# A change to a kernel

A Trainium2 kernel in Tile. Each change is traced through the code before it is run; then its result is given, and at the end why.

## The inputs

From the reference program:

~~~python
kernel_name = 'mk_macaron_d1_jaxref_r8_a7ddfe'
_drawn_inputs = setup_inputs
def setup_inputs(seed: int=0):
    np.random.seed(seed)
    _w = jnp.asarray
    def _L0_attn_setup():
        import jax, jax.numpy as jnp
        import numpy as np
        H = 32
        DN = 128
        DR = 64
        DV = 128
        DQ = DN + DR
        HID = 512
        NEG_INF = -1e+30
        key = jax.random.key(seed)
        k0, k1, k2, k3 = jax.random.split(key, 4)
        B, S = (4, 128)
        hidden_states = jax.random.normal(k0, (B, S, HID), dtype=jnp.float32)
        wq = jax.random.normal(k1, (HID, H * DQ), dtype=jnp.float32) * 0.02
        wkv = jax.random.normal(k2, (HID, H * (DN + DV) + DR), dtype=jnp.float32) * 0.02
        wo = jax.random.normal(k3, (H * DV, HID), dtype=jnp.float32) * 0.02
        return {'hidden_states': hidden_states, 'wq': wq, 'wkv': wkv, 'wo': wo}
    _L0_attn_in = _L0_attn_setup()
    def _L0_ffn_setup():
        import jax, jax.numpy as jnp
        import numpy as np
        BATCH, SEQ, D = (2, 256, 512)
        K, TOPK, RANK = (64, 16, 16)
        ALPHA = 32.0
        SCALING = ALPHA / RANK
        key = jax.random.key(seed)
        k1, k2, k3, k4 = jax.random.split(key, 4)
        x = jax.random.normal(k1, (BATCH, SEQ, D), dtype=jnp.float32)
        A = jax.random.normal(k2, (K, RANK, D), dtype=jnp.float32) * 0.02
        B = jax.random.normal(k3, (K, D, RANK), dtype=jnp.float32) * 0.02
        Wr = jax.random.normal(k4, (K, D), dtype=jnp.float32) * 0.02
        return {'x': x, 'A': A, 'B': B, 'Wr': Wr}
    _L0_ffn_in = _L0_ffn_setup()
    _d = {'L0_attn_hidden_states': _L0_attn_in['hidden_states'], 'L0_attn_wq': _L0_attn_in['wq'], 'L0_attn_wkv': _L0_attn_in['wkv'], 'L0_attn_wo': _L0_attn_in['wo'], 'L0_ffn_A': _L0_ffn_in['A'], 'L0_ffn_B': _L0_ffn_in['B'], 'L0_ffn_Wr': _L0_ffn_in['Wr']}
    _x0 = _d['L0_attn_hidden_states']
    _d['L0_attn_hidden_states'] = jax.random.normal(jax.random.fold_in(jax.random.key(seed), 1), (4, 256, 512), dtype=_x0.dtype)
    del _x0
    return _d
def setup_inputs(seed=0):
    import zlib
    import numpy as np
    out = dict(_drawn_inputs(seed))
    spreads = {}
    factors = {'L0_attn_wq': 4.189, 'L0_ffn_A': 2.73, 'L0_ffn_Wr': 2.896}
    for name, (base, spread) in spreads.items():
        noise = np.random.default_rng([zlib.crc32(name.encode()), seed]).standard_normal(out[name].shape)
        drawn = base * np.exp(spread * noise) if base else spread * noise
        out[name] = jnp.asarray(drawn.astype(out[name].dtype))
    for name, factor in factors.items():
        out[name] = (out[name] * factor).astype(out[name].dtype)
    return out
~~~

## The kernel

This version passes the check below.

~~~python
from contextlib import ExitStack
import concourse.bass as bass
import concourse.tile as tile
from concourse import mybir
from concourse._compat import with_exitstack
from concourse.masks import make_identity
F32 = mybir.dt.float32
AF = mybir.ActivationFunctionType
ALU = mybir.AluOpType
AX = mybir.AxisListType
P = 128
B, S, D = 4, 256, 512
N = B * S
NT = N // P
DC = D // P
H, DN, DR, DV = 32, 128, 64, 128
DQ = DN + DR
HG = 2
NG = H // HG
E, R = 64, 16
KR = E * R
KC = KR // P
SCALE = DQ ** -0.5
EPS = 1e-5
MASKED = -1e30
TAKEN = -3e38
@with_exitstack
def macaron_kernel(
    ctx: ExitStack,
    tc: tile.TileContext,
    x_in: bass.AP,
    wq: bass.AP,
    wkv: bass.AP,
    wo: bass.AP,
    a_t: bass.AP,
    b_t: bass.AP,
    wr_t: bass.AP,
    out: bass.AP,
):
    nc = tc.nc
    const = ctx.enter_context(tc.tile_pool(name="const", bufs=1))
    small = ctx.enter_context(tc.tile_pool(name="small", bufs=4))
    xscope = ctx.enter_context(ExitStack())
    xpool = xscope.enter_context(tc.tile_pool(name="xop", bufs=1))
    vpool = xscope.enter_context(tc.tile_pool(name="wv", bufs=1))
    ps_mm = ctx.enter_context(tc.tile_pool(name="ps_mm", bufs=4, space=bass.MemoryType.PSUM))
    ps_s = ctx.enter_context(tc.tile_pool(name="ps_s", bufs=2, space=bass.MemoryType.PSUM))
    ps_t = ctx.enter_context(tc.tile_pool(name="ps_t", bufs=2, space=bass.MemoryType.PSUM))
    x = const.tile([P, NT, D], F32, tag="x", name="x")
    def load_x(ts):
        for t in ts:
            nc.sync.dma_start(x[:, t, :], x_in[t * P : (t + 1) * P, :])
    load_x((0, 1))
    wr_sb = const.tile([P, DC, E], F32, tag="wr", name="wr_sb")
    nc.sync.dma_start(wr_sb, wr_t.rearrange("(c p) e -> p c e", p=P))
    ident = const.tile([P, P], F32, tag="ident", name="ident")
    make_identity(nc, ident)
    eps = const.tile([P, 1], F32, tag="eps", name="eps")
    nc.gpsimd.memset(eps, EPS)
    warm = const.tile([P, 1], F32, tag="warm", name="warm")
    nc.scalar.activation(warm, eps, AF.Sqrt)
    mask = const.tile([P, 3, P], F32, tag="mask", name="mask")
    nc.gpsimd.memset(mask, 0.0)
    for blk in (0, 2):
        nc.gpsimd.affine_select(
            out=mask[:, blk, :],
            in_=mask[:, blk, :],
            compare_op=ALU.is_ge,
            fill=MASKED,
            base=0,
            pattern=[[-1, P]],
            channel_multiplier=1,
        )
    mask_f = mask.rearrange("p b k -> p (b k)")
    def norm_stats(ts, name):
        n = len(ts)
        mv = small.tile([P, n, 2], F32, tag="mv", name=f"mv_{name}")
        for j, t in enumerate(ts):
            st = small.tile([P, nc.vector.BN_STATS_DIM], F32, tag="st", name=f"st_{name}_{t}")
            nc.vector.bn_stats(out=st, in_=x[:, t, :])
            nc.vector.bn_aggr(out=mv[:, j, :], in_=st)
        std = small.tile([P, n], F32, tag="std", name=f"std_{name}")
        nc.scalar.activation(std, mv[:, :, 1], AF.Sqrt, bias=eps)
        rstd = small.tile([P, n], F32, tag="rstd", name=f"rstd_{name}")
        nc.vector.reciprocal(rstd, std)
        return [(mv[:, j, 0:1], rstd[:, j : j + 1]) for j in range(n)]
    def norm_transposed(pool, t, stat, dst, name):
        mean, rstd = stat
        xn = pool.tile([P, D], F32, tag="xn", name=f"xn_{name}_{t}")
        nc.vector.tensor_scalar(xn, x[:, t, :], mean, rstd, ALU.subtract, ALU.mult)
        pt = ps_t.tile([P, DC, P], F32, tag="pt", name=f"ptx_{name}_{t}")
        for c in range(DC):
            nc.tensor.transpose(pt[:, c, :], xn[:, c * P : (c + 1) * P], ident)
        nc.scalar.copy(dst, pt if dst.ndim == 3 else pt.rearrange("p (o c) k -> p o c k", o=2))
    STEPS = (
        ("M1", 0, True, 0),
        ("M2", 2, True, 5),
        ("M6", 0, False, 2),
        ("M5", 1, True, 1),
        ("M7", 0, False, 4),
        ("M3", 1, False, 3),
        ("M4", 0, False, 6),
    )
    def left_sums(eng, s, a11, a12, a21, a22):
        s3 = s[3] if len(s) > 3 else a21
        eng.tensor_tensor(s[0], a21, a22, ALU.add)
        eng.tensor_tensor(s[1], s[0], a11, ALU.subtract)
        eng.tensor_tensor(s[2], a12, s[1], ALU.subtract)
        eng.tensor_tensor(s3, a11, a21, ALU.subtract)
        return {"M1": a11, "M2": a12, "M3": s[2], "M4": a22, "M5": s[0], "M6": s[1], "M7": s3}
    def right_sums(eng, t, b11, b12, b21, b22):
        eng.tensor_tensor(t[1], b22, b12, ALU.subtract)
        eng.tensor_tensor(b12, b12, b11, ALU.subtract)
        eng.tensor_tensor(t[0], b22, b12, ALU.subtract)
        eng.tensor_tensor(t[2], b21, t[0], ALU.subtract)
        return {"M1": b11, "M2": b21, "M3": b22, "M4": t[2], "M5": b12, "M6": t[0], "M7": t[1]}
    def seven(product, read, name):
        banks = {}
        for m, b, first, r in STEPS:
            if first:
                banks[b] = ps_mm.tile([P, 512], F32, tag="mm", name=f"{name}_{b}")
            product(m, banks[b], first)
            read(r, banks[b])
            yield
    def take(steps, n):
        for _ in range(n):
            next(steps, None)
    READS = ((0, 0, 0), (1, 1, 0), (0, 1, 0), (0, 1, 1), (1, 1, 1), (0, 0, 1), (1, 0, 0))
    LAST = (3, 4, 5, 6)
    def load_experts(scope, name, side, eng, between=None):
        pool = scope.enter_context(
            tc.tile_pool(name=f"{name}_w", bufs=1, side=side, reuse_waits="tile")
        )
        a_sb = pool.tile([P, DC, KR], F32, tag="a", name=f"a_{name}")
        a_v = a_t.rearrange("(c p) k -> p c k", p=P)
        at = pool.tile([P, 3, 2, 512], F32, tag="at", name=f"at_{name}")
        b_sb = pool.tile([P, KC, D], F32, tag="b", name=f"b_{name}")
        b_v = b_t.rearrange("(c p) d -> p c d", p=P)
        def a_block(k, n):
            return slice(2 * k, 2 * k + 2), slice(512 * n, 512 * n + 512)
        def b_block(k, n):
            return slice(4 * k, 4 * k + 4), slice(256 * n, 256 * n + 256)
        order = ((0, 0), (0, 1), (1, 1), (1, 0))
        for kn in order:
            c, e = a_block(*kn)
            nc.sync.dma_start(a_sb[:, c, e], a_v[:, c, e])
        if between is not None:
            between()
        for k in range(2):
            c = slice(4 * k, 4 * k + 4)
            nc.sync.dma_start(b_sb[:, c, :], b_v[:, c, :])
        bt = pool.tile([P, 3, 4, 256], F32, tag="bt", name=f"bt_{name}")
        every = [(k, n) for k in range(2) for n in range(2)]
        a_of = [a_sb[(slice(None), *a_block(*kn))] for kn in every]
        b_of = [b_sb[(slice(None), *b_block(*kn))] for kn in every]
        return (
            right_sums(eng, [at[:, i] for i in range(3)], *a_of),
            lambda: right_sums(nc.gpsimd, [bt[:, i] for i in range(3)], *b_of),
        )
    def ffn(name, pairs, a_right, b_sums, after):
        with ExitStack() as scope:
            work = scope.enter_context(
                tc.tile_pool(name=f"{name}_work", bufs=2, side="right", reuse_waits="tile")
            )
            def gates(n, ps):
                sc = work.tile([P, E], F32, tag="sc", name=f"sc_{n}")
                nc.vector.tensor_copy(sc, ps)
                top = work.tile([P, 8], F32, tag="top", name=f"top_{n}")
                nc.vector.max(out=top, in_=sc)
                left = work.tile([P, E], F32, tag="left", name=f"left_{n}")
                nc.vector.match_replace(
                    out=left, in_to_replace=top, in_values=sc, imm_value=TAKEN
                )
                top2 = work.tile([P, 8], F32, tag="top2", name=f"top2_{n}")
                nc.vector.max(out=top2, in_=left)
                left2 = work.tile([P, E], F32, tag="left2", name=f"left2_{n}")
                nc.vector.match_replace(
                    out=left2, in_to_replace=top2, in_values=left, imm_value=TAKEN
                )
                nmax = work.tile([P, 1], F32, tag="nmax", name=f"nmax_{n}")
                nc.vector.tensor_scalar_mul(nmax, top[:, 0:1], -1.0)
                ex = work.tile([P, E], F32, tag="ex", name=f"ex_{n}")
                nc.scalar.activation(ex, sc, AF.Exp, bias=nmax)
                gate = work.tile([P, E], F32, tag="gate", name=f"gate_{n}", bufs=4)
                den = work.tile([P, 1], F32, tag="den", name=f"den_{n}")
                nc.vector.scalar_tensor_tensor(
                    gate, left2, TAKEN, ex, ALU.is_equal, ALU.mult, accum_out=den
                )
                rden = work.tile([P, 1], F32, tag="rden", name=f"rden_{n}")
                nc.vector.reciprocal(rden, den)
                nc.vector.tensor_scalar_mul(gate, gate, rden)
                return gate
            def prepare(pair):
                n = f"{name}_{pair[0]}"
                stats = norm_stats(pair, n)
                xt = work.tile([P, 2, DC, P], F32, tag="fxT", name=f"fxT_{n}")
                for i, t in enumerate(pair):
                    norm_transposed(work, t, stats[i], xt[:, i], name)
                xs = work.tile([P, 4, 2, P], F32, tag="fxs", name=f"fxs_{n}")
                left = left_sums(
                    nc.vector,
                    [xs[:, i] for i in range(4)],
                    xt[:, 0, 0:2],
                    xt[:, 0, 2:4],
                    xt[:, 1, 0:2],
                    xt[:, 1, 2:4],
                )
                gate = []
                for i, t in enumerate(pair):
                    ps = ps_s.tile([P, 512], F32, tag="s", name=f"pr_{name}_{t}")
                    for c in range(DC):
                        nc.tensor.matmul(
                            ps[:, :E],
                            lhsT=xt[:, i, c, :],
                            rhs=wr_sb[:, c, :],
                            start=(c == 0),
                            stop=(c == DC - 1),
                        )
                    gate.append(gates(f"{name}_{t}", ps[:, :E]))
                return left, gate
            def hidden(pair, left, hgs):
                n = f"{name}_{pair[0]}"
                hg = hgs[pair] = work.tile([P, 2, KR], F32, tag="hg", name=f"hg_{n}")
                def product(m, ps, first):
                    for c in range(2):
                        nc.tensor.matmul(
                            ps,
                            lhsT=left[m][:, c, :],
                            rhs=a_right[m][:, c, :],
                            start=first and c == 0,
                            stop=c == 1,
                            skip_group_check=True,
                        )
                def read(r, ps):
                    i, j, adds = READS[r]
                    to = hg[:, i, j * 512 : (j + 1) * 512]
                    if adds:
                        nc.vector.tensor_tensor(to, to, ps, ALU.add)
                    else:
                        nc.scalar.copy(to, ps)
                yield from seven(product, read, f"ph_{n}")
            def gated(hg, gate):
                ek = E // 2
                for j in range(2):
                    for i in range(2):
                        to = hg[:, i, j * 512 : (j + 1) * 512].rearrange("p (e r) -> p e r", r=R)
                        nc.gpsimd.tensor_tensor(
                            to,
                            to,
                            gate[i][:, j * ek : (j + 1) * ek].unsqueeze(2).to_broadcast([P, ek, R]),
                            ALU.mult,
                        )
            def turned(pair, hg):
                n = f"{name}_{pair[0]}"
                hgT = work.tile([P, 2, KC, P], F32, tag="hgT", name=f"hgT_{n}")
                for j in range(2):
                    for i in range(2):
                        pt = ps_t.tile([P, 4, P], F32, tag="pt", name=f"pth_{n}_{i}_{j}")
                        for c in range(4):
                            cc = j * 4 + c
                            nc.tensor.transpose(pt[:, c, :], hg[:, i, cc * P : (cc + 1) * P], ident)
                        nc.scalar.copy(hgT[:, i, j * 4 : j * 4 + 4, :], pt)
                hs = work.tile([P, 3, 4, P], F32, tag="hs", name=f"hs_{n}")
                return left_sums(
                    nc.vector,
                    [hs[:, i] for i in range(3)],
                    hgT[:, 0, 0:4],
                    hgT[:, 0, 4:8],
                    hgT[:, 1, 0:4],
                    hgT[:, 1, 4:8],
                )
            def back(pair, left, b_right):
                n = f"{name}_{pair[0]}"
                def product(m, ps, first):
                    for c in range(4):
                        nc.tensor.matmul(
                            ps[:, 0:256],
                            lhsT=left[m][:, c, :],
                            rhs=b_right[m][:, c, :],
                            start=first and c == 0,
                            stop=c == 3,
                            skip_group_check=True,
                        )
                def read(r, ps):
                    i, j, _ = READS[r]
                    to = x[:, pair[i], j * 256 : (j + 1) * 256]
                    nc.vector.tensor_tensor(to, to, ps[:, 0:256], ALU.add)
                for _ in seven(product, read, f"po_{n}"):
                    pass
            n = len(pairs)
            hgs, ready = {}, {0: prepare(pairs[0])}
            b_right = None
            for u in range(n + 1):
                hid = hidden(pairs[u], ready[u][0], hgs) if u < n else iter(())
                take(hid, 4)
                if u + 1 < n:
                    ready[u + 1] = prepare(pairs[u + 1])
                if b_right is None:
                    b_right = b_sums()
                if u > 1:
                    after(work, pairs[u - 2])
                if u > 0:
                    left = turned(pairs[u - 1], hgs[pairs[u - 1]])
                take(hid, 3)
                if u < n:
                    gated(hgs[pairs[u]], ready[u][1])
                if u > 0:
                    back(pairs[u - 1], left, b_right)
            after(work, pairs[n - 1])
    wq_v = wq.rearrange("(c p) (h e) -> p c h e", p=P, e=DQ)
    wk_v = wkv[:, : H * DN].rearrange("(c p) (h e) -> p c h e", p=P, e=DN)
    wv_v = wkv[:, H * DN : H * (DN + DV)].rearrange("(c p) (h e) -> p c h e", p=P, e=DV)
    wo_v = wo.rearrange("(h p) d -> p h d", p=P)
    OUTER = {"M1": 0, "M2": 1, "M7": 2, "M4": 3, "M5": 4, "M6": 5, "M3": 6}
    INNER = {"M1": 0, "M2": 1, "M4": 3, "M5": 4, "M6": 5, "M3": 6, "M7": 7}
    xop = xpool.tile([P, 7, 8, S], F32, tag="xop", name="xop")
    def inner_sums(lo, hi):
        o = slice(lo, hi)
        left_sums(nc.vector, [xop[:, o, i] for i in range(4, 8)], *(xop[:, o, i] for i in range(4)))
    def norm_pair(work, pair):
        half, a = divmod(pair[0] // 2, 2)
        sl = slice(2 * a, 2 * a + 2)
        for i, (t, st) in enumerate(zip(pair, norm_stats(pair, f"a{pair[0]}"))):
            dst = xop[:, 2 * half : 2 * half + 2, sl, i * P : (i + 1) * P]
            norm_transposed(work, t, st, dst, "a")
        if half:
            left_sums(
                nc.vector, [xop[:, 4 + i, sl] for i in range(3)], *(xop[:, i, sl] for i in range(4))
            )
        elif a:
            inner_sums(0, 2)
    raw, rights, outs = {}, {}, {}
    def load(kind, p):
        if p >= NG:
            return
        pool = opool if kind == "o" else vpool
        w = pool.tile([P, HG, 512], F32, tag="w", name=f"w{kind}_{p}", bufs=2 if kind == "o" else 1)
        if kind == "o":
            nc.sync.dma_start(w, wo_v[:, p * HG : (p + 1) * HG, :])
        else:
            for j in range(HG):
                nc.sync.dma_start(
                    w[:, j, :].rearrange("p (c e) -> p c e", c=DC), wv_v[:, :, p * HG + j]
                )
        raw[kind, p] = w
    def sums_of(kind, p):
        if p >= NG:
            return
        w = raw[kind, p]
        pool = opool if kind == "o" else vpool
        t = pool.tile([P, 3, 256], F32, tag="t", name=f"t{kind}_{p}", bufs=2 if kind == "o" else 1)
        if kind == "o":
            b = [w[:, k, n * 256 : (n + 1) * 256] for k in range(2) for n in range(2)]
        else:
            b = [w[:, n, k * 256 : (k + 1) * 256] for k in range(2) for n in range(2)]
        rights[kind, p] = right_sums(nc.gpsimd, [t[:, i, :] for i in range(3)], *b)
    def load_qk(p, eng):
        if p >= NG:
            return
        w = {
            m: qkpool.tile([P, 7, P], F32, tag="w", name=f"wqk_{p}_{m}")
            for m in ("M1", "M5", "M2", "M6", "M7", "M3", "M4")
        }
        for m, k, n in (("M1", 0, 0), ("M5", 0, 1), ("M2", 1, 0), ("M3", 1, 1)):
            for i, view in enumerate((wq_v, wk_v)):
                nc.sync.dma_start(
                    w[m][:, i : i + 3 : 2], view[:, 2 * k : 2 * k + 2, p * HG + n, 0:DN]
                )
        right_sums(
            eng, [w[m][:, 0:4] for m in ("M6", "M7", "M4")],
            *(w[m][:, 0:4] for m in ("M1", "M5", "M2", "M3")),
        )
        rights["qk", p] = {
            m: right_sums(eng, [t[:, i] for i in range(4, 7)], *(t[:, i] for i in range(4)))
            for m, t in w.items()
        }
    load("v", 0)
    sums_of("v", 0)
    with ExitStack() as scope:
        experts = load_experts(
            scope, "f1", "right", nc.vector, lambda: load_x(range(2, NT))
        )
        ffn("f1", [(t, t + 1) for t in range(0, NT, 2)], *experts, after=norm_pair)
    attention = ExitStack()
    qkpool = attention.enter_context(
        tc.tile_pool(name="wqk", bufs=8, side="right", reuse_waits="tile")
    )
    work = attention.enter_context(tc.tile_pool(name="work", bufs=2, side="right"))
    hold = attention.enter_context(tc.tile_pool(name="hold", bufs=2, side="right"))
    opool = attention.enter_context(tc.tile_pool(name="wo", bufs=2, side="right"))
    pairs = attention.enter_context(tc.tile_pool(name="pairs", bufs=2, side="right"))
    qks, vs, attns = {}, {}, {}
    BLOCK = ((0, 3), (1, 2))
    def make_qk(p):
        if p >= NG:
            return
        right = rights["qk", p]
        dst = qks[p] = pairs.tile([P, 4, 2, 512], F32, tag="qk", name=f"qk_{p}")
        def part(blocks, r):
            i, j, _ = READS[r]
            return dst[:, blocks, j, i * S : (i + 1) * S]
        def stage(ms, read, name):
            def product(n, ps, first):
                for i, m in enumerate(ms):
                    nc.tensor.matmul(
                        ps[:, i * S : (i + 1) * S],
                        lhsT=right[m][n],
                        rhs=xop[:, OUTER[m], INNER[n]],
                        start=first and i == 0,
                        stop=True,
                        skip_group_check=True,
                    )
            def read_all(r, ps):
                read(r, ps[:, 0 : len(ms) * S].rearrange("p (m s) -> p m s", s=S))
            yield from seven(product, read_all, f"pqk_{p}_{name}")
        def fresh(r, ps):
            to = part(slice(1, 3), r)
            if READS[r][2]:
                nc.vector.tensor_tensor(to, to, ps, ALU.add)
            else:
                nc.scalar.copy(to, ps)
        def branch(r, ps):
            to = part(slice(0, 2), r)
            of = to if READS[r][2] else part(slice(1, 2), r).to_broadcast([P, 2, S])
            nc.vector.tensor_tensor(to, of, ps, ALU.add)
            done(r, 3, 1, 2)
        def onto(blocks):
            def read(r, ps):
                to = part(blocks, r)
                nc.vector.tensor_tensor(to, to, ps, ALU.add)
                if len(range(*blocks.indices(4))) == 2:
                    done(r, 2, 1, 2)
            return read
        def done(r, to, a, b):
            if r in LAST:
                to, a, b = (part(slice(k, k + 1), r) for k in (to, a, b))
                nc.gpsimd.tensor_tensor(to, a, b, ALU.add)
        yield from stage(("M1", "M5"), fresh, "a")
        yield from stage(("M2", "M6"), branch, "b")
        if p > 0:
            sums_of("v", p)
        yield from stage(("M7", "M3"), onto(slice(1, 4, 2)), "c")
        yield from stage(("M4",), onto(slice(1, 2)), "d")
        load_qk(p + 1, nc.gpsimd)
    def make_v(p):
        if p >= NG:
            return
        right = rights["v", p]
        dst = vs[p] = pairs.tile([P, NT, HG, DV], F32, tag="v", name=f"v_{p}")
        def product(m, ps, first):
            for t in range(4):
                for c in range(2):
                    nc.tensor.matmul(
                        ps[:, t * P : (t + 1) * P],
                        lhsT=xop[:, OUTER[m], t // 2 * 2 + c, t % 2 * P : (t % 2 + 1) * P],
                        rhs=right[m][:, c * P : (c + 1) * P],
                        start=first and t == 0 and c == 0,
                        stop=c == 1,
                        skip_group_check=True,
                    )
        def read(r, ps):
            i, j, adds = READS[r]
            to = dst[:, i * 4 : (i + 1) * 4, j, :]
            of = ps.rearrange("p (t e) -> p t e", t=4)
            if adds:
                nc.vector.tensor_tensor(to, to, of, ALU.add)
            else:
                nc.scalar.copy(to, of)
        yield from seven(product, read, f"pv_{p}")
        load("v", p + 1)
    def out_sums(p, eng):
        a = attns[p]
        s = hold.tile([P, 3, 512], F32, tag="so", name=f"so_{p}", bufs=1)
        lefts = left_sums(
            eng,
            [s[:, i, :] for i in range(3)],
            a[:, 0, 0:512],
            a[:, 1, 0:512],
            a[:, 0, 512:1024],
            a[:, 1, 512:1024],
        )
        sums_of("o", p)
        outs[p] = lefts
    def project(p, u):
        lefts, right = outs[p], rights["o", p]
        def product(m, ps, first):
            for tt in range(2):
                nc.tensor.matmul(
                    ps[:, tt * 256 : (tt + 1) * 256],
                    lhsT=lefts[m][:, (2 * u + tt) * P : (2 * u + tt + 1) * P],
                    rhs=right[m],
                    start=first and tt == 0,
                    stop=True,
                    skip_group_check=True,
                )
        def read(r, ps):
            i, j, _ = READS[r]
            to = x[:, i * 4 + 2 * u : i * 4 + 2 * u + 2, j * 256 : (j + 1) * 256]
            nc.vector.tensor_tensor(to, to, ps.rearrange("p (t d) -> p t d", t=2), ALU.add)
        yield from seven(product, read, f"po_{p}_{u}")
    def probs(h, b):
        n = f"{h}_{b}"
        p, j = divmod(h, HG)
        half, a = divmod(b, 2)
        qT, kT = (qks[p][:, BLOCK[half][j], i, a * S : (a + 1) * S] for i in range(2))
        ps = ps_s.tile([P, 512], F32, tag="s", name=f"ps_{n}")
        nc.tensor.matmul(ps[:, 0:P], lhsT=qT[:, 0:P], rhs=kT[:, 0:P], start=True, stop=True)
        nc.tensor.matmul(ps[:, P : 3 * P], lhsT=qT[:, P : 2 * P], rhs=kT, start=True, stop=True)
        s = work.tile([P, 3 * P], F32, tag="s", name=f"s_{n}", bufs=3)
        least = small.tile([P, 2], F32, tag="least", name=f"least_{n}")
        den = small.tile([P, 2], F32, tag="aden", name=f"aden_{n}")
        rden = small.tile([P, 2], F32, tag="arden", name=f"arden_{n}")
        parts = (slice(0, P), slice(P, 3 * P))
        for i, cols in enumerate(parts):
            nc.vector.tensor_tensor_reduce(
                out=s[:, cols],
                in0=ps[:, cols],
                in1=mask_f[:, cols],
                scale=-SCALE,
                scalar=-TAKEN,
                op0=ALU.add,
                op1=ALU.min,
                accum_out=least[:, i : i + 1],
            )
        for i, cols in enumerate(parts):
            nc.scalar.activation(
                s[:, cols],
                s[:, cols],
                AF.Exp,
                bias=least[:, i : i + 1],
                scale=-1.0,
                accum_out=den[:, i : i + 1],
            )
        nc.vector.reciprocal(rden, den)
        for i, cols in enumerate(parts):
            nc.scalar.mul(s[:, cols], s[:, cols], rden[:, i : i + 1])
        return s
    def attend(h, b, pr):
        n = f"{h}_{b}"
        p, j = divmod(h, HG)
        if p not in attns:
            attns[p] = hold.tile([P, HG, N], F32, tag="attn", name=f"attn_{p}")
        pt = ps_t.tile([P, 4, P], F32, tag="pt", name=f"ptp_{n}")
        for blk in range(3):
            nc.tensor.transpose(pt[:, blk, :], pr[:, blk * P : (blk + 1) * P], ident)
        pT = work.tile([P, 3 * P], F32, tag="pT", name=f"pT_{n}")
        nc.vector.tensor_copy(pT, pt[:, 0:3, :].rearrange("p b k -> p (b k)"))
        po = ps_t.tile([P, 512], F32, tag="pt", name=f"pa_{n}")
        nc.tensor.matmul(
            po[:, 0 : 2 * P],
            lhsT=vs[p][:, 2 * b, j, :],
            rhs=pT[:, 0 : 2 * P],
            start=True,
            stop=False,
        )
        nc.tensor.matmul(
            po[:, P : 2 * P],
            lhsT=vs[p][:, 2 * b + 1, j, :],
            rhs=pT[:, 2 * P : 3 * P],
            start=False,
            stop=True,
        )
        nc.scalar.copy(attns[p][:, j, b * S : (b + 1) * S], po[:, 0:S])
    def chain(*parts):
        for part in parts:
            yield from part
    load_qk(0, nc.vector)
    inner_sums(4, 6)
    inner_sums(2, 4)
    inner_sums(6, 7)
    first_qk, first_v = make_qk(0), make_v(0)
    take(first_v, 3)
    for _ in range(4):
        take(first_qk, 6)
        take(first_v, 1)
    for _ in chain(first_qk, first_v):
        pass
    SHARES = (5, 5, 6, 6, 6, 2, 2, 3)
    pending = []
    projecting = iter(())
    for p in range(NG):
        load("o", p)
        making = chain(make_qk(p + 1), make_v(p + 1))
        for j in range(HG):
            h = p * HG + j
            for b in range(B):
                unit = j * B + b
                pending.append((h, b, probs(h, b)))
                share = SHARES[unit]
                for k in range(share):
                    take(making, 1)
                    if unit > 0 and k in (share // 3, share - 1):
                        take(projecting, 1)
                if len(pending) > 1:
                    attend(*pending.pop(0))
                if unit == 0 and p == NG - 1:
                    xscope.close()
                    experts = load_experts(ctx, "f2", "left", nc.gpsimd)
                if unit == 0 and p > 0:
                    out_sums(p - 1, nc.gpsimd)
                    projecting = chain(*(project(p - 1, u) for u in range(2)))
        for _ in making:
            pass
    attend(*pending.pop(0))
    for _ in projecting:
        pass
    out_sums(NG - 1, nc.vector)
    for u in range(2):
        for _ in project(NG - 1, u):
            pass
    attention.close()
    def store(_, pair):
        for t in pair:
            nc.sync.dma_start(out[t * P : (t + 1) * P, :], x[:, t, :])
    ffn("f2", [(t, t + 4) for t in range(4)], *experts, after=store)
def kernel(
    L0_attn_hidden_states,
    L0_attn_wq,
    L0_attn_wkv,
    L0_attn_wo,
    L0_ffn_A,
    L0_ffn_B,
    L0_ffn_Wr,
):
    import numpy as np
    import concourse.bacc as bacc
    from concourse.bass_utils import run_bass_kernel_spmd
    given = {
        "x": np.asarray(L0_attn_hidden_states).reshape(N, D),
        "wq": np.asarray(L0_attn_wq),
        "wkv": np.asarray(L0_attn_wkv),
        "wo": np.asarray(L0_attn_wo),
        "a_t": np.asarray(L0_ffn_A).reshape(KR, D).T,
        "b_t": np.asarray(L0_ffn_B).transpose(0, 2, 1).reshape(KR, D),
        "wr_t": np.asarray(L0_ffn_Wr).T,
    }
    nc = bacc.Bacc("TRN2", target_bir_lowering=False, num_devices=1)
    arrays, args = {}, []
    for name, a in given.items():
        a = np.ascontiguousarray(a)
        arrays[f"in_{name}"] = a
        args.append(
            nc.dram_tensor(f"in_{name}", a.shape, mybir.dt.from_np(a.dtype), kind="ExternalInput").ap()
        )
    args.append(nc.dram_tensor("out_x", (N, D), F32, kind="ExternalOutput").ap())
    with tile.TileContext(nc) as tc:
        macaron_kernel(tc, *args)
    r = run_bass_kernel_spmd(nc, [arrays], core_ids=[0])
    return r.results[0]["out_x"].reshape(B, S, D)
~~~

## The check

Each version is built for the chip and then run in the instruction-level simulator with its race detector on. The run must end, and the outputs must be finite and agree with the reference within bounds. A version can fail by a data race, a semaphore race, a deadlock, NaN or inf, wrong values, a read of memory that it has not written, or a refusal by the build. The simulator fills memory that was never written with NaN and refuses most reads of bytes that still belong to an earlier tile. Tile gives a tile its slot at its first write; tiles of one tag take their slots in the order in which the code first writes them, while other ready work may be reordered; a deadlock over slots is found when the kernel is built.

## Change 1, to the kernel above

~~~diff
--- before.py
+++ after.py
@@ -43,8 +43,8 @@
     xscope = ctx.enter_context(ExitStack())
     xpool = xscope.enter_context(tc.tile_pool(name="xop", bufs=1))
     vpool = xscope.enter_context(tc.tile_pool(name="wv", bufs=1))
-    ps_mm = ctx.enter_context(tc.tile_pool(name="ps_mm", bufs=4, space=bass.MemoryType.PSUM))
-    ps_s = ctx.enter_context(tc.tile_pool(name="ps_s", bufs=2, space=bass.MemoryType.PSUM))
+    ps_mm = ctx.enter_context(tc.tile_pool(name="ps_mm", bufs=5, space=bass.MemoryType.PSUM))
+    ps_s = ctx.enter_context(tc.tile_pool(name="ps_s", bufs=1, space=bass.MemoryType.PSUM))
     ps_t = ctx.enter_context(tc.tile_pool(name="ps_t", bufs=2, space=bass.MemoryType.PSUM))
     x = const.tile([P, NT, D], F32, tag="x", name="x")
     def load_x(ts):
@@ -207,7 +207,7 @@
                 )
                 gate = []
                 for i, t in enumerate(pair):
-                    ps = ps_s.tile([P, 512], F32, tag="s", name=f"pr_{name}_{t}")
+                    ps = ps_mm.tile([P, 512], F32, tag="mm", name=f"pr_{name}_{t}")
                     for c in range(DC):
                         nc.tensor.matmul(
                             ps[:, :E],
@@ -391,6 +391,9 @@
     pairs = attention.enter_context(tc.tile_pool(name="pairs", bufs=2, side="right"))
     qks, vs, attns = {}, {}, {}
     BLOCK = ((0, 3), (1, 2))
+    def chain(*parts):
+        for part in parts:
+            yield from part
     def make_qk(p):
         if p >= NG:
             return
@@ -437,11 +440,10 @@
                 nc.gpsimd.tensor_tensor(to, a, b, ALU.add)
         yield from stage(("M1", "M5"), fresh, "a")
         yield from stage(("M2", "M6"), branch, "b")
-        if p > 0:
-            sums_of("v", p)
         yield from stage(("M7", "M3"), onto(slice(1, 4, 2)), "c")
+        sums_of("v", p + 1)
+        load_qk(p + 1, nc.gpsimd)
         yield from stage(("M4",), onto(slice(1, 2)), "d")
-        load_qk(p + 1, nc.gpsimd)
     def make_v(p):
         if p >= NG:
             return
@@ -466,8 +468,10 @@
                 nc.vector.tensor_tensor(to, to, of, ALU.add)
             else:
                 nc.scalar.copy(to, of)
-        yield from seven(product, read, f"pv_{p}")
-        load("v", p + 1)
+        for i, _ in enumerate(seven(product, read, f"pv_{p}")):
+            if i == 6:
+                load("v", p + 1)
+            yield
     def out_sums(p, eng):
         a = attns[p]
         s = hold.tile([P, 3, 512], F32, tag="so", name=f"so_{p}", bufs=1)
@@ -479,7 +483,6 @@
             a[:, 0, 512:1024],
             a[:, 1, 512:1024],
         )
-        sums_of("o", p)
         outs[p] = lefts
     def project(p, u):
         lefts, right = outs[p], rights["o", p]
@@ -544,7 +547,8 @@
         for blk in range(3):
             nc.tensor.transpose(pt[:, blk, :], pr[:, blk * P : (blk + 1) * P], ident)
         pT = work.tile([P, 3 * P], F32, tag="pT", name=f"pT_{n}")
-        nc.vector.tensor_copy(pT, pt[:, 0:3, :].rearrange("p b k -> p (b k)"))
+        nc.scalar.copy(pT, pt[:, 0:3, :].rearrange("p b k -> p (b k)"))
+        yield
         po = ps_t.tile([P, 512], F32, tag="pt", name=f"pa_{n}")
         nc.tensor.matmul(
             po[:, 0 : 2 * P],
@@ -561,53 +565,58 @@
             stop=True,
         )
         nc.scalar.copy(attns[p][:, j, b * S : (b + 1) * S], po[:, 0:S])
-    def chain(*parts):
-        for part in parts:
-            yield from part
-    load_qk(0, nc.vector)
+    load_qk(0, nc.gpsimd)
     inner_sums(4, 6)
     inner_sums(2, 4)
     inner_sums(6, 7)
     first_qk, first_v = make_qk(0), make_v(0)
-    take(first_v, 3)
-    for _ in range(4):
-        take(first_qk, 6)
+    take(first_v, 5)
+    for n in (5, 5, 30):
+        take(first_qk, n)
         take(first_v, 1)
-    for _ in chain(first_qk, first_v):
-        pass
-    SHARES = (5, 5, 6, 6, 6, 2, 2, 3)
-    pending = []
-    projecting = iter(())
+    UNITS = (
+        "vvbvv",
+        "vvbv",
+        "qoqbqoq",
+        "qoqbqoq",
+        "qoqbqoq",
+        "qoqbqoqoq",
+        "qoqbqoqoq",
+        "qoqqbqoqq",
+    )
+    LAST_UNITS = ("", "b", "oob", "oob", "oob", "oob", "ooob", "ooob")
+    attending = []
+    nothing = iter(())
     for p in range(NG):
         load("o", p)
-        making = chain(make_qk(p + 1), make_v(p + 1))
-        for j in range(HG):
+        last = p == NG - 1
+        streams = {"q": make_qk(p + 1), "v": make_v(p + 1), "o": nothing}
+        for unit in range(HG * B):
+            j, b = divmod(unit, B)
             h = p * HG + j
-            for b in range(B):
-                unit = j * B + b
-                pending.append((h, b, probs(h, b)))
-                share = SHARES[unit]
-                for k in range(share):
-                    take(making, 1)
-                    if unit > 0 and k in (share // 3, share - 1):
-                        take(projecting, 1)
-                if len(pending) > 1:
-                    attend(*pending.pop(0))
-                if unit == 0 and p == NG - 1:
-                    xscope.close()
-                    experts = load_experts(ctx, "f2", "left", nc.gpsimd)
-                if unit == 0 and p > 0:
-                    out_sums(p - 1, nc.gpsimd)
-                    projecting = chain(*(project(p - 1, u) for u in range(2)))
-        for _ in making:
-            pass
-    attend(*pending.pop(0))
-    for _ in projecting:
-        pass
+            streams["b"] = nothing
+            if len(attending) > last:
+                streams["b"] = attending.pop(0)
+                take(streams["b"], 1)
+            attending.append(attend(h, b, probs(h, b)))
+            for k in (LAST_UNITS if last else UNITS)[unit]:
+                take(streams[k], 1)
+            if unit == last and p > 0:
+                out_sums(p - 1, nc.gpsimd)
+                streams["o"] = chain(*(project(p - 1, u) for u in range(2)))
+            if unit == 0 and last:
+                xscope.close()
+                experts = load_experts(ctx, "f2", "left", nc.gpsimd)
+        for k in "qvo":
+            take(streams[k], 100)
+        sums_of("o", p)
+    projecting = [project(NG - 1, u) for u in range(2)]
     out_sums(NG - 1, nc.vector)
-    for u in range(2):
-        for _ in project(NG - 1, u):
-            pass
+    for steps in attending:
+        take(steps, 2)
+    for n in (2, 7):
+        for steps in projecting:
+            take(steps, n)
     attention.close()
     def store(_, pair):
         for t in pair:
~~~

### Trace

1. Hunks in order.
 - PSUM pools: `ps_mm` 4 to 5, `ps_s` 2 to 1, `ps_t` stays at 2.
 - `prepare`: the router tile `pr_` moves from `ps_s` tag "s" to `ps_mm` tag "mm".
 - `chain` moves up.
 - `make_qk`: `sums_of("v", p + 1)` and `load_qk(p + 1, ...)` now stand between stages "c" and "d" (qkpool "w", vpool "t").
 - `make_v`: `load("v", p + 1)` runs inside the seventh step.
 - `out_sums`: loses `sums_of("o", p)`.
 - `attend`: becomes a generator with one `yield`, and pT is copied by `nc.scalar`.
 - Main loop: `load_qk(0, nc.gpsimd)`, a new prologue, `UNITS`, `LAST_UNITS`, `attending`, and a new tail around `out_sums(NG - 1, nc.vector)`.

2. PSUM total: each [P,512] fp32 tile is 2048 bytes, one bank. 5 + 1 + 2 = 8 banks, and the Trainium skill's PSUM page gives 8 per partition. It fits exactly.

3. Router tiles in "mm": can they starve `hidden`? `take(hid, 4)` runs M1 (bank 0), M2 (bank 2), M6 (bank 0) and M5 (bank 1), so three tiles are live. `prepare` then first writes two router tiles, which makes five. Routers are released by `nc.vector.tensor_copy(sc, ps)`, and that copy depends on nothing in hidden's last three steps. Those steps open no bank. `back` takes three more after hidden ends. No cycle.

4. Does a single "s" bank block `probs`? The tile's last readers are the two `tensor_tensor_reduce` calls of the same `probs`. The next unit waits for them and nothing else. Closed.

5. `load_qk(p + 1)` before stage "d": stage "d" still reads `right["M4"]`, whose seven views all lie in tile w["M4"] of p. The other six old tiles had their last readers in stages "a" (M1, M5), "b" (M2, M6) and "c" (M7, M3), all emitted earlier. One live tile plus seven new ones is 8, and the pool has `bufs=8`. For their slots the new DMAs wait only on work that is already emitted. Closed at a count of exactly 8.

6. Is `raw["v", p + 1]` defined when `make_qk(p)` asks for it?
 - Prologue: five v steps, five q, sixth v, five q, seventh v. At i == 6 `load("v", 1)` runs. Then `take(first_qk, 30)` resumes after q step 21 and finds raw["v", 1].
 - Middle trip, p = 5: units 0 and 1 hold 4 + 3 = 7 v steps, so `load("v", 7)` has run before the first q in unit 2. q counts are 4+4+4+5+5+6 = 28, equal to four stages of seven.
 - `right = rights["v", p]` in `make_v(p + 1)` was set in the previous trip.
 - The one-slot "w" and "t" tiles are rewritten after step 7's matmuls of the old owner were emitted. Closed.

7. v slots: in unit 0, "vvbvv" issues the first v steps before "b". v_{p+1} needs the slot of v_{p-1}, which the second half of `attend(p-1, unit 7)` still reads. Is that a deadlock? The ScalarE copy into v_{p+1} waits for the `po` matmuls. Those need vs[p-1], pT and a "pt" bank. pT's copy was emitted before the v steps and depends on none of them. Other ready work may be ordered ahead of a write that waits for a slot, and two held "mm" banks out of five do not stop `po`. It is a stall, not a cycle.

8. `attend` in two steps: `take(streams["b"], 1)` emits the transposes and the pT copy; the "b" letter emits the two matmuls and the copy to attns. Every string in `UNITS` has exactly one b. ScalarE reading PSUM and writing SBUF is allowed by the Trainium skill's PSUM page. For p < 15, unit 0's "b" finishes unit 7 of p-1 before `if unit == last and p > 0` calls `out_sums(p - 1)` (unit == False means 0). attns[p-1] is complete there.

9. Output projection: o letters in units 2 to 7 are 2+2+2+3+3+2 = 14, two projects of seven. `rights["o", p-1]` was set by `sums_of("o", p)` at the end of the previous trip. For the last p, 2+2+2+2+3+3 = 14. Closed.

10. Last trip, p = 15, `last` True. Unit 0: `len(attending) > last` is 1 > 1, false, so nothing is popped, and the append makes two. Unit 1 pops (p14, unit 7), its "b" finishes it, and `out_sums(14)` follows because unit == 1. Units 2 to 7 pop units 0 to 5 of p = 15. Total entries are 1 + 8 = 9 and pops are 7, so two remain: unit 6 (j=1, b=2) and unit 7 (j=1, b=3). Neither has started. The "s" tag has three slots; two are held, so that fits.

11. Does the tail finish them before attns[15] is read? The order is `sums_of("o", p)`, `projecting = [...]` (unstarted generators), `out_sums(NG - 1, nc.vector)`, and only then `for steps in attending: take(steps, 2)`. `out_sums` passes `a[:, 1, 512:1024]` as a22, and `left_sums` begins with `eng.tensor_tensor(s[0], a21, a22, ALU.add)`. The missing writes are `nc.scalar.copy(attns[p][:, j, b * S : (b + 1) * S], ...)` with j = 1 and b = 2, 3. These are columns 512:768 and 768:1024, the whole of a22.

12. Could tracking still place the writes first? Dependencies follow the order in which the code issues accesses: the read precedes the writes, so the copies become write-after-read and wait for the add. No schedule reverses it. attn_15 takes a slot of the two-deep "attn" tag at its first write, in unit 2. attn_14 is still live then, so the slot is the one attn_13 had. The bytes of a22 were never written as attn_15 and still belong to the earlier tile. The simulator refuses such a read.

13. In the passing tail, `attend(*pending.pop(0))` stood before `out_sums(NG - 1, nc.vector)`, with one entry pending. That write-before-read order is what the change lost.

14. Remaining places: `for n in (2, 7)` interleaves two projects with at most three banks each. Each opens bank 0 and bank 2 in its first two steps, and bank 2 is released after its read. So 0, 2, 0, 2 and then bank 1 fit in five. `xscope.close()` at p = 15 comes after every xop reader. Nothing there fails.

15. Weighing: slots, PSUM and names close, so the build should finish. On every schedule the VectorE add of step 11 reads half of head 1 of attn_15 before it is written. The forecast is a refused read of unwritten or stale tile memory near the end of attention.

Verdict before the run: it reads memory that it has not written, or goes out of bounds (chance of passing: 3 in 100).

### Result

The version read memory that it had not written, or went out of bounds.

~~~text
RuntimeError: Attempt to read data for sbuf tensor attn_15_8314 (id: 1022) accessed memory that's potentially conflicting with
  - attn_13_7430 (line 545, id: 914)
~~~

## Trying a fix

Step 11 found it: `attn_15_8314` is read by `out_sums(NG - 1, nc.vector)` before the two remaining generators in `attending` write columns 512:1024 of j = 1, so those bytes still belong to `attn_13_7430`, as step 12 says. The repair must finish both generators first.

~~~diff
--- before.py
+++ after.py
@@ -612,7 +612,7 @@
         sums_of("o", p)
     projecting = [project(NG - 1, u) for u in range(2)]
-    out_sums(NG - 1, nc.vector)
     for steps in attending:
         take(steps, 2)
+    out_sums(NG - 1, nc.vector)
     for n in (2, 7):
         for steps in projecting:
~~~

With the swap, `take(steps, 2)` runs each remaining `attend` to its end, so all eight column blocks of `attns[15]` are written before `left_sums` reads them. The earlier call, `out_sums(14)`, already follows its last "b". The two attends use the "pt" banks one after the other, and the projects start later, within five "mm" banks. The remaining risk is a fault in the second ffn that the refused read hid; nothing printed points to one. Chance of passing: 93 in 100.

The patched version passed the check.

The pass confirms that draining `attending` before `out_sums(NG - 1, nc.vector)` removes the refused read and that the tail's values agree with the reference; the patched version was not run on a chip. The patch cures the fault and adds only order that the data need. It gives up only the order at fault in the change and keeps the interleaved projects. The printed code shows no second place to mend.

## Why change 1 failed

The deciding rule comes from the code and the stated Tile behaviour: dependencies follow the order in which accesses are written, so a copy written after its reader waits for that reader. The earlier tail was protected by finishing its one pending `attend` first.

A chip would be harmed too: the code puts the read before the writes, so the sums built on a22 would use attn_13's values for columns 512:1024 of head 1 (not run).

The trace in hindsight. Step 11 decided it, with step 10's count of nine entries and seven pops, and step 12 named attn_13's slot as the message does. Recounted: 28 q steps, 7 v steps and 14 o steps per full trip, 8 PSUM banks, and 1 + 7 of 8 qk slots all agree.

The simulator reached attn_15, so the build found no slot deadlock; that closes the doubts of steps 3, 5 and 7, of which 7 leaned on permitted reordering. Step 3 overcounts: bank 2 has no use after the one read of M2, so after `take(hid, 4)` only banks 0 and 1 have to be held, not three tiles; its conclusion stands. The patched version leaves those lines unchanged. It also keeps step 14's interleaved projects. The failing run stopped before their values could be checked, and the passing run checked them.

To carry over. When a change defers writes, in a pending list or in generators, or moves their reader, count the entries left after the last loop, and check that the code issues the writes of each before the first read that needs them.
